# A change to a kernel

A Trainium2 kernel in Tile. Each change is traced through the code before it is run; then its result is given, and at the end why.

## The inputs

From the reference program:

~~~python
kernel_name = 'mk_perceiver_d2_seqx_r4_3895b4'
~~~

The reference program's inputs, by name, type and shape:

~~~text
x: float32 [64, 32, 256]
ctx_1024: float32 [64, 257, 256]
mask_SxS2_ik1: int32 [32, 257]
L0_xattn_Wq: float32 [256, 256]
L0_xattn_bq: float32 [256]
L0_xattn_Wk: float32 [256, 256]
L0_xattn_bk: float32 [256]
L0_xattn_Wv: float32 [256, 256]
L0_xattn_bv: float32 [256]
L0_attn_ln1_g: float32 [256]
L0_attn_ln1_b: float32 [256]
L0_attn_ln2_g: float32 [256]
L0_attn_ln2_b: float32 [256]
L0_attn_time_decay: float32 [256]
L0_attn_time_first: float32 [256]
L0_attn_tm_k: float32 [1, 1, 256]
L0_attn_tm_v: float32 [1, 1, 256]
L0_attn_tm_r: float32 [1, 1, 256]
L0_attn_Wk: float32 [256, 256]
L0_attn_Wv: float32 [256, 256]
L0_attn_Wr: float32 [256, 256]
L0_attn_Wo: float32 [256, 256]
L0_attn_cm_k: float32 [1, 1, 256]
L0_attn_cm_r: float32 [1, 1, 256]
L0_attn_Wck: float32 [1024, 256]
L0_attn_Wcr: float32 [256, 256]
L0_attn_Wcv: float32 [256, 1024]
L0_ffn_Wg: float32 [256, 8]
L0_ffn_We: float32 [8, 256, 256]
L0_ffn_be: float32 [8, 256]
L1_xattn_wq: float32 [256, 256]
L1_xattn_wk: float32 [128, 256]
L1_xattn_wv: float32 [128, 256]
L1_xattn_wo: float32 [256, 256]
L1_xattn_ln_gamma: float32 [256]
L1_xattn_ln_beta: float32 [256]
L1_attn_in_proj_w: float32 [1024, 256]
L1_attn_in_proj_b: float32 [1024]
L1_attn_conv_w: float32 [512, 1, 4]
L1_attn_conv_b: float32 [512]
L1_attn_x_proj_w: float32 [33, 512]
L1_attn_x_proj_b: float32 [33]
L1_attn_A_log: float32 [512, 16]
L1_attn_D: float32 [512]
L1_attn_out_proj_w: float32 [256, 512]
L1_attn_out_proj_b: float32 [256]
L1_attn_ln_gamma: float32 [256]
L1_attn_ln_beta: float32 [256]
L1_ffn_gate_w: float32 [8, 256]
L1_ffn_gate_b: float32 [8]
L1_ffn_rms_w: float32 [8]
L1_ffn_w1: float32 [8, 256, 512]
L1_ffn_b1: float32 [8, 512]
L1_ffn_w2: float32 [8, 512, 256]
L1_ffn_b2: float32 [8, 256]
~~~

## The kernel

This version passes the check below. Parts that the changes do not touch are left out, as marked.

~~~python
from contextlib import ExitStack
import concourse.bass as bass
import concourse.tile as tile
from concourse import mybir
from concourse.masks import make_identity
from concourse._compat import with_exitstack
F32 = mybir.dt.float32
BF16 = mybir.dt.bfloat16
I32 = mybir.dt.int32
AF = mybir.ActivationFunctionType
ALU = mybir.AluOpType
AX = mybir.AxisListType
P = 128
NB, T, S, D = 64, 32, 257, 256
NTOK = NB * T
NT = NTOK // P
NBLK = 4
BT = NTOK // NBLK
NEG = -1.0e9
BIG = -1.0e38
MAGIC = 12582912.0
LN_EPS = 1e-5
RMS_EPS = 1e-6
F32_EPS = 1.1920928955078125e-07
_CHAN = [
# ... lines 26 to 34 left out
CHAN_AT, _n = {}, 0
for _name, _k in _CHAN:
    CHAN_AT[_name] = _n
    _n += _k
NCHAN = _n
class Ctx:
    pass
def _consts(k):
    nc, c = k.nc, k.const
    k.ident = c.tile([P, P], F32, name="ident", tag="ident")
    make_identity(nc, k.ident)
    k.identb = c.tile([P, P], BF16, name="identb", tag="identb")
    nc.vector.tensor_copy(k.identb, k.ident)
    k.ones = c.tile([P, P], F32, name="ones", tag="ones")
    nc.gpsimd.memset(k.ones, 1.0)
    k.eps = {}
    for j, e in enumerate((LN_EPS, RMS_EPS, F32_EPS)):
        k.eps[e] = c.tile([P, 1], F32, name=f"eps{j}", tag=f"eps{j}")
        nc.gpsimd.memset(k.eps[e], e)
    k.bmask = c.tile([P, 4], F32, name="bmask", tag="bmask")
    nc.vector.tensor_reduce(k.bmask, k.ident.rearrange("p (j n) -> p j n", n=32), AX.X, ALU.add)
    k.chan = c.tile([P, NCHAN], F32, name="chan", tag="chan")
    nc.scalar.dma_start(k.chan, k.i["chan"])
def _chan(k, name, j=0):
    at = CHAN_AT[name] + j
    return k.chan[:, at : at + 1]
def _rsqrt(k, out, in_, scale, eps):
    n = in_.shape[0]
    k.nc.scalar.activation(out, in_, AF.Sqrt, bias=k.eps[eps][:n], scale=scale)
    k.nc.vector.reciprocal(out, out)
def _stats(k, tiles, tag):
    nc = k.nc
    mv = k.small.tile([P, 4, 2], F32, name="mv", tag=f"mv{tag}")
    for j, t in enumerate(tiles):
        st = k.small.tile([P, 6], F32, name="st", tag="st")
        nc.vector.bn_stats(st, t)
        nc.vector.bn_aggr(mv[:, j, :], st)
    rstd = k.small.tile([P, 4], F32, name="rstd", tag=f"rstd{tag}")
    _rsqrt(k, rstd, mv[:, :, 1], 1.0, LN_EPS)
    return mv, rstd
def _norm(k, out, x, mv, rstd, j):
    k.nc.vector.tensor_scalar(out, x, mv[:, j, 0:1], rstd[:, j : j + 1], ALU.subtract, ALU.mult)
def _to_channels(k, tiles, evac):
    for c in range(2):
        ps = k.psa.tile([P, BT], F32, name="tps", tag="a")
        for j, t in enumerate(tiles):
            k.nc.tensor.transpose(ps[:, j * P : (j + 1) * P], t[:, c * P : (c + 1) * P], k.ident)
        evac(c, ps)
def _load_w(k, pool, name, nk, n, eng=None):
    t = pool.tile([P, nk, n], F32, name=f"w_{name}", tag=f"w_{name}")
    (eng or k.nc.sync).dma_start(t, k.i[name].rearrange("(k p) n -> p k n", p=P))
    return t
def stage0(k):
    nc, i = k.nc, k.i
    with ExitStack() as es:
        w = es.enter_context(k.tc.tile_pool(name="w0", bufs=1))
        blk = es.enter_context(k.tc.tile_pool(name="blk0", bufs=2))
        ld = es.enter_context(k.tc.tile_pool(name="ld0", bufs=2))
        wk = es.enter_context(k.tc.tile_pool(name="wk0", bufs=2))
# ... lines 94 to 96 left out
        bv = w.tile([1, D], F32, name="bv", tag="bv")
        nc.scalar.dma_start(bv, i["L0_xattn_bv"])
        mask = w.tile([P, S], I32, name="mask", tag="mask")
        for j in range(4):
            nc.scalar.dma_start(mask[32 * j : 32 * j + 32, :], i["mask_SxS2_ik1"])
        off = w.tile([P, S], I32, name="off", tag="off")
        nc.vector.tensor_scalar(off, mask, 0.0, None, ALU.is_equal)
        neg = w.tile([P, S], F32, name="neg", tag="neg")
        nc.gpsimd.memset(neg, NEG)
        for b in range(NBLK):
# ... lines 107 to 109 left out
            for j in range(4):
                t = wk.tile([P, D], F32, name="xn", tag="xn", bufs=4)
                _norm(k, t, xs[j], mv, rstd, j)
                xn.append(t)
            xnT = blk.tile([P, 2, BT], F32, name="xnT", tag="xnT", bufs=1)
            _to_channels(k, xn, lambda c, ps: nc.scalar.copy(xnT[:, c, :], ps))
            qT = blk.tile([P, 2, BT], F32, name="qT", tag="qT", bufs=1)
            for o in range(2):
                ps = k.psa.tile([P, BT], F32, name="qps", tag="a")
# ... lines 119 to 121 left out
            qk = blk.tile([P, 2, BT], F32, name="qk", tag="qk")
            for d in range(2):
                ps = k.psa.tile([P, BT], F32, name="qkps", tag="a")
# ... lines 125 to 127 left out
            qb = k.small.tile([P, 4], F32, name="qb", tag="qb")
            ps = k.psb.tile([P, 4], F32, name="qbps", tag="b")
# ... lines 130 to 136 left out
            for j in range(4):
                g = 4 * b + j
                cT = ld.tile([P, 4, 2, S], F32, name="cT", tag="cT")
                nc.sync.dma_start(cT, i["ctxT"][g])
                cn = ld.tile([P, 4, 2, D], F32, name="cn", tag="cn")
                for e in range(4):
                    nc.sync.dma_start(cn[:, e], i["ctx"][4 * g + e, 0 : 2 * P, :].rearrange("(m p) d -> p m d", p=P))
                cl = ld.tile([4, D], F32, name="cl", tag="cl")
                nc.sync.dma_start(cl, i["ctx"][4 * g : 4 * g + 4, 2 * P, :])
                _quant_ctx(k, cn.rearrange("p e m d -> p (e m) d"), 8, P, k.cq[:, 8 * g : 8 * g + 8, :], k.cdq[:, 8 * g : 8 * g + 8], wk)
                sc = k.psa.tile([P, S], F32, name="sc", tag="a")
                for e in range(4):
                    r = slice(32 * e, 32 * e + 32)
                    for c in range(2):
                        nc.tensor.matmul(
# ... lines 152 to 154 left out
                s = wk.tile([P, S], F32, name="s", tag="s")
                nc.vector.tensor_scalar(s, sc, qb[:, j : j + 1], None, ALU.add)
                nc.vector.copy_predicated(s, off, neg)
                nm = k.small.tile([P, 1], F32, name="nm", tag="nm")
                nc.vector.tensor_reduce(nm, s, AX.X, ALU.max, negate=True)
                sm = k.small.tile([P, 1], F32, name="sm", tag="sm")
                p = wk.tile([P, S], F32, name="p", tag="p")
                nc.scalar.activation(p, s, AF.Exp, bias=nm, accum_out=sm)
                rs = k.small.tile([P, 1], F32, name="rs", tag="rs")
                nc.vector.reciprocal(rs, sm)
                pl = k.small.tile([P, 4], F32, name="pl", tag="pl")
                nc.vector.tensor_scalar(pl, k.bmask, p[:, 2 * P : 2 * P + 1], None, ALU.mult)
                pt_ps = k.psb.tile([P, 3, P], F32, name="pt_ps", tag="b")
                for m in range(2):
                    nc.tensor.transpose(pt_ps[:, m, :], p[:, m * P : (m + 1) * P], k.ident)
                nc.tensor.transpose(pt_ps[0:4, 2, :], pl, k.ident)
                pt = wk.tile([P, 3, P], F32, name="pt", tag="pt")
                nc.scalar.copy(pt[:, 0:2, :], pt_ps[:, 0:2, :])
                nc.scalar.copy(pt[0:4, 2, :], pt_ps[0:4, 2, :])
                av_ps = k.psb.tile([P, D], F32, name="av_ps", tag="b")
                nc.tensor.matmul(av_ps, pt[0:4, 2, :], cl, start=True, stop=False, skip_group_check=True)
                for m in range(2):
                    for e in range(4):
                        r = slice(32 * e, 32 * e + 32)
                        nc.tensor.matmul(av_ps[r, :], pt[:, m, r], cn[:, e, m, :], start=False, stop=m == 1, skip_group_check=True)
                av = wk.tile([P, D], F32, name="av", tag="av")
                nc.scalar.activation(av, av_ps, AF.Copy, scale=rs)
                avT_ps = k.psb.tile([P, 2, P], F32, name="avT_ps", tag="b")
                for c in range(2):
                    nc.tensor.transpose(avT_ps[:, c, :], av[:, c * P : (c + 1) * P], k.ident)
                avT = wk.tile([P, 2, P], F32, name="avT", tag="avT")
                nc.scalar.copy(avT, avT_ps)
                o_ps = k.psb.tile([P, D], F32, name="o_ps", tag="b")
                for c in range(2):
# ... lines 189 to 191 left out
def _quant_ctx(k, src, nt, n, ints, dq, pool):
    nc = k.nc
    ss = k.small.tile([P, 8], F32, name="ss", tag="q_ss")
    for t in range(nt):
        junk = pool.tile([P, D], F32, name="junk", tag="junk", bufs=1)
        nc.scalar.activation(junk[:n], src[:, t, :], AF.Square, accum_out=ss[:n, t : t + 1])
    rr = k.small.tile([P, 8], F32, name="rr", tag="q_rr")
    _rsqrt(k, rr[:n, :nt], ss[:n, :nt], 1.0 / D, RMS_EPS)
    _quant_tail(k, src, nt, n, rr, ints, dq, pool)
def _quant_tail(k, src, nt, n, rr, ints, dq, pool):
    nc = k.nc
    am = k.small.tile([P, 8], F32, name="am", tag="q_am")
    nc.vector.tensor_reduce(am[:n, :nt], src, AX.X, ALU.max, apply_absolute_value=True)
    nc.vector.tensor_tensor(am[:n, :nt], am[:n, :nt], rr[:n, :nt], ALU.mult)
    nc.vector.tensor_scalar(am[:n, :nt], am[:n, :nt], 1e-5, None, ALU.max)
    nc.vector.tensor_scalar(dq, am[:n, :nt], 1.0 / 127.0, None, ALU.mult)
    sc = k.small.tile([P, 8], F32, name="qsc", tag="q_sc")
    nc.vector.reciprocal(sc[:n, :nt], am[:n, :nt])
    nc.vector.tensor_scalar(sc[:n, :nt], sc[:n, :nt], 127.0, None, ALU.mult)
    nc.vector.tensor_tensor(sc[:n, :nt], sc[:n, :nt], rr[:n, :nt], ALU.mult)
    r = pool.tile([P, nt, D], F32, name="r", tag="q_r", bufs=1)
    for t in range(nt):
        nc.vector.tensor_scalar(r[:n, t, :], src[:, t, :], sc[:n, t : t + 1], MAGIC, ALU.mult, ALU.add)
    nc.vector.tensor_scalar(ints, r[:n], MAGIC, 127.0, ALU.subtract, ALU.min)
def _shift_mix(k, pool, hT, names):
    nc = k.nc
    d = pool.tile([P, 2, 16, T], F32, name="d", tag="u")
    nc.vector.tensor_tensor(
        d.rearrange("p c b t -> p (c b) t"),
        hT[:, :, :, 1:].rearrange("p c b t -> p (c b) t"),
        hT[:, :, :, 0:T].rearrange("p c b t -> p (c b) t"),
        ALU.subtract,
    )
    outs = []
    for n in names:
        o = pool.tile([P, 2, 16, T], F32, name="mix", tag="u")
        for c in range(2):
            nc.vector.scalar_tensor_tensor(o[:, c], d[:, c], _chan(k, n, c), hT[:, c, :, 0:T], ALU.mult, ALU.add)
        outs.append(o.rearrange("p c b t -> p c (b t)"))
    return outs
def stage1(k):
    nc, i = k.nc, k.i
    with ExitStack() as es:
        w = es.enter_context(k.tc.tile_pool(name="w1", bufs=1))
        u = es.enter_context(k.tc.tile_pool(name="u1", bufs=9))
        wk = es.enter_context(k.tc.tile_pool(name="wk1", bufs=1))
        wT = {n: _load_w(k, w, f"L0_attn_W{n}T", 2, D) for n in ("k", "v", "r", "o", "cr")}
        wck = _load_w(k, w, "L0_attn_WckT", 2, 4 * D)
        wcv = _load_w(k, w, "L0_attn_WcvT", 8, D)
        wdec = w.tile([P, 2], F32, name="wdec", tag="wdec")
        at = CHAN_AT["L0_attn_time_decay"]
        nc.scalar.activation(wdec, k.chan[:, at : at + 2], AF.Exp)
        nc.vector.tensor_scalar(wdec, wdec, -1.0, None, ALU.mult)
        wt = w.tile([P, 2, 16, T + 1], F32, name="wt", tag="wt")
        nc.gpsimd.memset(wt, BIG)
        for c in range(2):
            nc.vector.tensor_copy(wt[:, c, :, 1:], wdec[:, c : c + 1].unsqueeze(2).to_broadcast([P, 16, T]))
        def padded(name, fill):
            t = w.tile([P, 2, 16, T + 1], F32, name=name, tag=name)
            nc.gpsimd.memset(t, fill)
            return t
        hT, kp = padded("hT", 0.0), padded("kp", BIG)
        e1b, e2b, e2bv, vp = (padded(n, 0.0) for n in ("e1b", "e2b", "e2bv", "vp"))
        def seq(t):
            return t.rearrange("p c b t -> p (c b t)")
        def cur(t):
            return t[:, :, :, 1:].rearrange("p c b t -> p (c b) t")
        def prev(t):
            return t[:, :, :, 0:T].rearrange("p c b t -> p (c b) t")
        def flat(t):
            return t.rearrange("p c b t -> p (c b) t")
        def new(name="u"):
            return u.tile([P, 2, 16, T], F32, name=name, tag="u")
        def new_p(name):
            return u.tile([P, 2, 16, T + 1], F32, name=name, tag="u")
        def project(wname, xT, evac):
            for o in range(2):
                ps = k.psa.tile([P, BT], F32, name="prj", tag="a")
                for c in range(2):
                    nc.tensor.matmul(ps, wT[wname][:, c, o * P : (o + 1) * P], xT[:, c, :], start=c == 0, stop=c == 1)
                evac(o, ps)
        def norm_to(xs, scales, g, b):
            def evac(c, ps):
                nc.scalar.activation(
                    hT[:, c, :, 1:], ps.rearrange("p (b t) -> p b t", t=T), AF.Identity,
                    bias=_chan(k, b, c), scale=_chan(k, g, c),
                )
            hn = []
            for j in range(4):
                t = wk.tile([P, D], F32, name="hn", tag="hn", bufs=4)
                nc.vector.tensor_scalar(t, xs[j], scales[0][:, j, 0:1], scales[1][:, j : j + 1], ALU.subtract, ALU.mult)
                hn.append(t)
            _to_channels(k, hn, evac)
        for b in range(NBLK):
            xs = k.x[4 * b : 4 * b + 4]
            mv, rstd = _stats(k, xs, "1")
            xn = []
            for j in range(4):
                t = wk.tile([P, D], F32, name="xn", tag="xn", bufs=6)
                _norm(k, t, xs[j], mv, rstd, j)
                xn.append(t)
            r2 = k.small.tile([P, 4], F32, name="r2", tag="r2")
            nc.vector.tensor_tensor(r2, rstd, rstd, ALU.mult)
            nc.vector.tensor_tensor(r2, r2, mv[:, :, 1], ALU.mult)
            _rsqrt(k, r2, r2, 1.0, LN_EPS)
            nc.vector.tensor_tensor(r2, r2, rstd, ALU.mult)
            norm_to(xs, (mv, r2), "L0_attn_ln1_g", "L0_attn_ln1_b")
            xk, xv, xr = _shift_mix(k, u, hT, ["L0_attn_tm_k", "L0_attn_tm_v", "L0_attn_tm_r"])
            def seqs(ps):
                return ps.rearrange("p (b t) -> p b t", t=T)
            project("k", xk, lambda o, ps: nc.scalar.copy(kp[:, o, :, 1:], seqs(ps)))
            project("v", xv, lambda o, ps: nc.scalar.copy(vp[:, o, :, 1:], seqs(ps)))
            sr = new("sr")
            project("r", xr, lambda o, ps: nc.scalar.activation(sr[:, o], seqs(ps), AF.Sigmoid))
            pp = new_p("pp")
            nc.vector.tensor_tensor_scan(seq(pp), seq(wt), seq(kp), BIG, ALU.add, ALU.max)
            t1 = new("t1")
            nc.vector.tensor_tensor(flat(t1), prev(pp), cur(wt), ALU.add)
            nc.vector.tensor_tensor(flat(t1), flat(t1), cur(pp), ALU.subtract)
            nc.scalar.activation(cur(e1b), flat(t1), AF.Exp)
            t2 = new("t2")
            nc.gpsimd.tensor_tensor(flat(t2), cur(kp), cur(pp), ALU.subtract)
            nc.scalar.activation(cur(e2b), flat(t2), AF.Exp)
            nc.gpsimd.tensor_tensor(cur(e2bv), cur(e2b), cur(vp), ALU.mult)
            aa, bb = new_p("aa"), new_p("bb")
            nc.vector.tensor_tensor_scan(seq(aa), seq(e1b), seq(e2bv), 0.0, ALU.mult, ALU.add)
            nc.vector.tensor_tensor_scan(seq(bb), seq(e1b), seq(e2b), 0.0, ALU.mult, ALU.add)
            p, e1, e2 = new("p"), new("e1"), new("e2")
            for c in range(2):
                uc = _chan(k, "L0_attn_time_first", c)
                nc.vector.scalar_tensor_tensor(p[:, c], kp[:, c, :, 1:], uc, pp[:, c, :, 0:T], ALU.add, ALU.max)
                nc.vector.scalar_tensor_tensor(e2[:, c], kp[:, c, :, 1:], uc, p[:, c], ALU.add, ALU.subtract)
            nc.gpsimd.tensor_tensor(flat(e1), prev(pp), flat(p), ALU.subtract)
            nc.scalar.activation(e2, e2, AF.Exp)
            nc.scalar.activation(e1, e1, AF.Exp)
            num, den = new("num"), new("den")
            nc.vector.tensor_tensor(flat(den), flat(e1), prev(bb), ALU.mult)
            nc.vector.tensor_tensor(flat(den), flat(den), flat(e2), ALU.add)
            nc.vector.reciprocal(flat(den), flat(den))
            nc.gpsimd.tensor_tensor(flat(e2), flat(e2), cur(vp), ALU.mult)
            nc.vector.tensor_tensor(flat(num), flat(e1), prev(aa), ALU.mult)
            nc.vector.tensor_tensor(flat(num), flat(num), flat(e2), ALU.add)
            nc.gpsimd.tensor_tensor(flat(sr), flat(sr), flat(den), ALU.mult)
            nc.vector.tensor_tensor(flat(num), flat(num), flat(sr), ALU.mult)
            rw = num.rearrange("p c b t -> p c (b t)")
            for j in range(4):
                ps = k.psb.tile([P, D], F32, name="wo", tag="b")
                for c in range(2):
                    nc.tensor.matmul(ps, rw[:, c, j * P : (j + 1) * P], wT["o"][:, c, :], start=c == 0, stop=c == 1)
                nc.vector.tensor_tensor(xn[j], ps, xn[j], ALU.add)
                nc.gpsimd.tensor_tensor(xs[j], xs[j], xn[j], ALU.add)
            mv2, rstd2 = _stats(k, xn, "1b")
            norm_to(xn, (mv2, rstd2), "L0_attn_ln2_g", "L0_attn_ln2_b")
            xk, xr = _shift_mix(k, u, hT, ["L0_attn_cm_k", "L0_attn_cm_r"])
            kk = wk.tile([P, 8, BT], F32, name="kk", tag="kk")
            for h in range(8):
                ps = k.psa.tile([P, BT], F32, name="ck", tag="a")
                for c in range(2):
                    nc.tensor.matmul(ps, wck[:, c, h * P : (h + 1) * P], xk[:, c, :], start=c == 0, stop=c == 1)
                nc.scalar.activation(kk[:, h, :], ps, AF.Relu)
                nc.gpsimd.tensor_tensor(kk[:, h, :], kk[:, h, :], kk[:, h, :], ALU.mult)
            for j in range(4):
                r = slice(j * P, (j + 1) * P)
                ps = k.psb.tile([P, D], F32, name="cr", tag="b")
                for c in range(2):
                    nc.tensor.matmul(ps, xr[:, c, r], wT["cr"][:, c, :], start=c == 0, stop=c == 1)
                sg = wk.tile([P, D], F32, name="sg", tag="sg", bufs=2)
                nc.scalar.activation(sg, ps, AF.Sigmoid)
                ps2 = k.psb.tile([P, D], F32, name="cv", tag="b")
                for h in range(8):
                    nc.tensor.matmul(ps2, kk[:, h, r], wcv[:, h, :], start=h == 0, stop=h == 7)
                nc.vector.tensor_tensor(sg, ps2, sg, ALU.mult)
                nc.gpsimd.tensor_tensor(xs[j], xs[j], sg, ALU.add)
def stage2(k):
    nc, i = k.nc, k.i
    E = 8
    with ExitStack() as es:
        w = es.enter_context(k.tc.tile_pool(name="w2", bufs=1))
        wk = es.enter_context(k.tc.tile_pool(name="wk2", bufs=2))
        wg = _load_w(k, w, "L0_ffn_Wg", 2, E)
        we = w.tile([P, 2, E, D], F32, name="we", tag="we")
        for c in range(2):
            nc.sync.dma_start(we[:, c], i["L0_ffn_We"][:, c * P : (c + 1) * P, :].rearrange("e p d -> p e d"))
        be = w.tile([E, D], F32, name="be", tag="be")
        nc.scalar.dma_start(be, i["L0_ffn_be"])
        before = w.tile([P, E, E], F32, name="before", tag="before")
        nc.gpsimd.memset(before, 0.0)
        for e in range(1, E):
            nc.gpsimd.memset(before[:, e, 0:e], 1.0)
        for b in range(NBLK):
            xs = k.x[4 * b : 4 * b + 4]
            mv, rstd = _stats(k, xs, "2")
            xn = []
            for j in range(4):
                t = wk.tile([P, D], F32, name="xn", tag="xn", bufs=8)
                _norm(k, t, xs[j], mv, rstd, j)
                xn.append(t)
            xT = wk.tile([P, 2, BT], F32, name="xT", tag="xT")
            _to_channels(k, xn, lambda c, ps: nc.scalar.copy(xT[:, c, :], ps))
            lg = k.psb.tile([P, 4, E], F32, name="lg", tag="b")
            for j in range(4):
                for c in range(2):
                    nc.tensor.matmul(lg[:, j, :], xT[:, c, j * P : (j + 1) * P], wg[:, c, :], start=c == 0, stop=c == 1)
            def rows(name):
                return k.small.tile([P, 4], F32, name=name, tag=name)
            def over(t):
                return t.unsqueeze(2).to_broadcast([P, 4, E])
            mx, sm = rows("mx"), rows("sm")
            pr = wk.tile([P, 4, E], F32, name="pr", tag="pr")
            nc.vector.tensor_reduce(mx, lg, AX.X, ALU.max)
            nc.vector.tensor_tensor(pr, lg, over(mx), ALU.subtract)
            nc.scalar.activation(pr, pr, AF.Exp)
            nc.vector.tensor_reduce(sm, pr, AX.X, ALU.add)
            nc.vector.reciprocal(sm, sm)
            nc.vector.tensor_tensor(pr, pr, over(sm), ALU.mult)
            mine = pr.unsqueeze(3).to_broadcast([P, 4, E, E])
            other = pr.unsqueeze(2).to_broadcast([P, 4, E, E])
            gt = wk.tile([P, 4, E, E], F32, name="gt", tag="gt")
            eq = wk.tile([P, 4, E, E], F32, name="eq", tag="eq")
            nc.vector.tensor_tensor(gt, other, mine, ALU.is_gt)
            nc.vector.tensor_tensor(eq, other, mine, ALU.is_equal)
            nc.vector.tensor_tensor(eq, eq, before.unsqueeze(1).to_broadcast([P, 4, E, E]), ALU.mult)
            nc.vector.tensor_tensor(gt, gt, eq, ALU.add)
            rank = wk.tile([P, 4, E], F32, name="rank", tag="rank")
            nc.vector.tensor_reduce(rank, gt, AX.X, ALU.add)
            nc.vector.tensor_scalar(rank, rank, 2.0, None, ALU.is_lt)
            nc.vector.tensor_tensor(pr, pr, rank, ALU.mult)
            nc.vector.tensor_reduce(sm, pr, AX.X, ALU.add)
            nc.vector.reciprocal(sm, sm)
            nc.vector.tensor_tensor(pr, pr, over(sm), ALU.mult)
            gT_ps = k.psb.tile([P, BT], F32, name="gT_ps", tag="b")
            for j in range(4):
                nc.tensor.transpose(gT_ps[0:E, j * P : (j + 1) * P], pr[:, j, :], k.ident)
            gT = wk.tile([E, BT], F32, name="gT", tag="gT")
            nc.scalar.copy(gT, gT_ps[0:E, :])
            for j in range(4):
                r = slice(j * P, (j + 1) * P)
                ps = k.psb.tile([P, D], F32, name="beps", tag="b")
                nc.tensor.matmul(ps, gT[:, r], be, start=True, stop=True)
                nc.vector.tensor_tensor(xs[j], ps, xs[j], ALU.add)
                for e in range(0, E, 2):
                    ps = k.psa.tile([P, 2, D], F32, name="weps", tag="a")
                    for c in range(2):
                        nc.tensor.matmul(ps, xT[:, c, r], we[:, c, e : e + 2, :], start=c == 0, stop=c == 1)
                    for f in range(2):
                        nc.vector.scalar_tensor_tensor(
                            xs[j], ps[:, f, :], pr[:, j, e + f : e + f + 1], xs[j], ALU.mult, ALU.add
                        )
def _weights_quant(k, w, wk):
# ... lines 441 to 443 left out
    for n in ("L1_xattn_wqT", "L1_xattn_wkvT", "L1_xattn_woT"):
        raw[n] = wk.tile([P, 2, D], F32, name=f"raw_{n}", tag="raw", bufs=3)
        nc.sync.dma_start(raw[n], i[n].rearrange("(k p) n -> p k n", p=P))
    sums = wk.tile([P, 4], F32, name="wsums", tag="wsums")
    for j, (_, n, lo, hi) in enumerate(parts):
        nc.vector.tensor_reduce(sums[:, j : j + 1], raw[n][:, :, lo:hi], AX.XY, ALU.add, apply_absolute_value=True)
    tot = k.psb.tile([P, 4], F32, name="wtot", tag="b")
    nc.tensor.matmul(tot, k.ones, sums, start=True, stop=True)
    mw = w.tile([P, 4], F32, name="mw", tag="mw")
    for j, (_, n, lo, hi) in enumerate(parts):
        nc.vector.tensor_scalar(mw[:, j : j + 1], tot[:, j : j + 1], 1.0 / ((hi - lo) * D), 1e-5, ALU.mult, ALU.max)
    sc = wk.tile([P, 4], F32, name="wsc", tag="wsc")
    nc.vector.reciprocal(sc, mw)
    wb = {n: w.tile([P, 2, D], BF16, name=f"b_{n}", tag=f"b_{n}") for n in raw}
    for j, (_, n, lo, hi) in enumerate(parts):
        r = wk.tile([P, 2, D], F32, name="wr", tag="wr")[:, :, 0 : hi - lo]
# ... lines 460 to 463 left out
def stage3(k):
    nc, i = k.nc, k.i
    with ExitStack() as es:
        w = es.enter_context(k.tc.tile_pool(name="w3", bufs=1))
        wk = es.enter_context(k.tc.tile_pool(name="wk3", bufs=2))
        wq, wkv, wo, mw = _weights_quant(k, w, wk)
        gamma = w.tile([P, D], F32, name="gamma", tag="gamma")
        beta = w.tile([P, D], F32, name="beta", tag="beta")
        nc.scalar.dma_start(gamma, i["L1_xattn_ln_gamma"].partition_broadcast(P))
        nc.scalar.dma_start(beta, i["L1_xattn_ln_beta"].partition_broadcast(P))
        half = w.tile([P, 2], F32, name="half", tag="half")
        nc.vector.tensor_reduce(half, k.ident.rearrange("p (i l d) -> p l i d", l=2, d=16), AX.XY, ALU.add)
        diag = w.tile([4, 4, 32], F32, name="diag", tag="diag")
        nc.vector.tensor_copy(diag, k.ident[0:4, 0:4].unsqueeze(2).to_broadcast([4, 4, 32]))
        pick = w.tile([NB, NB, 4], F32, name="pick", tag="pick")
        nc.vector.tensor_copy(pick, k.ident[0:NB, 0:NB].unsqueeze(2).to_broadcast([NB, NB, 4]))
        qsc = w.tile([P, 1], F32, name="qsc", tag="qsc")
        nc.vector.tensor_tensor(qsc, mw[:, 0:1], mw[:, 1:2], ALU.mult)
        nc.vector.tensor_scalar(qsc, qsc, 0.25, None, ALU.mult)
        last = w.tile([NB, 1, D], F32, name="last", tag="last")
        nc.sync.dma_start(last[:, 0, :], i["ctx"][:, 2 * P, :])
        lq = w.tile([NB, 1, D], BF16, name="lq", tag="lq")
        ldq = w.tile([NB, 1], F32, name="ldq", tag="ldq")
        _quant_ctx(k, last, 1, NB, lq, ldq, wk)
        lqT_ps = k.psb.tile([P, 2, NB], BF16, name="lqT_ps", tag="b")
        for c in range(2):
            nc.tensor.transpose(lqT_ps[:, c, :], lq[:, 0, c * P : (c + 1) * P], k.identb[0:NB, 0:NB])
        lqT = w.tile([P, 2, NB], BF16, name="lqT", tag="lqT")
        nc.scalar.copy(lqT, lqT_ps)
        lkv_ps = k.psb.tile([NB, D], F32, name="lkv_ps", tag="b")
        for c in range(2):
            nc.tensor.matmul(lkv_ps, lqT[:, c, :], wkv[:, c, :], start=c == 0, stop=c == 1)
        lkv = w.tile([NB, D], F32, name="lkv", tag="lkv")
        nc.vector.tensor_scalar(lkv, lkv_ps, ldq, None, ALU.mult)
        lkT_ps = k.psb.tile([P, NB], F32, name="lkT_ps", tag="b")
        nc.tensor.transpose(lkT_ps, lkv[:, 0:P], k.ident[0:NB, 0:NB])
        lkT = w.tile([P, NB], F32, name="lkT", tag="lkT")
        nc.scalar.copy(lkT, lkT_ps)
        for b in range(NBLK):
            xs = k.x[4 * b : 4 * b + 4]
            mv, rstd = _stats(k, xs, "3")
            xn = wk.tile([P, 4, D], F32, name="xn", tag="xn")
            for j in range(4):
                _norm(k, xn[:, j, :], xs[j], mv, rstd, j)
            rr = k.small.tile([P, 8], F32, name="rr", tag="q_rr")
# ... lines 509 to 511 left out
            xq = wk.tile([P, 4, D], BF16, name="xq", tag="xq")
            dq = k.small.tile([P, 4], F32, name="dq", tag="dq")
            _quant_tail(k, xn, 4, P, rr, xq, dq, wk)
            nc.vector.tensor_scalar(dq, dq, qsc, None, ALU.mult)
            o4 = wk.tile([P, 4, 4, 2, 2, 16], F32, name="o4", tag="o4")
            for j in range(4):
                g = 4 * b + j
                xqT_ps = k.psb.tile([P, 2, P], BF16, name="xqT_ps", tag="b")
                for c in range(2):
                    nc.tensor.transpose(xqT_ps[:, c, :], xq[:, j, c * P : (c + 1) * P], k.identb)
                xqT = wk.tile([P, 2, P], BF16, name="xqT", tag="xqT")
                nc.scalar.copy(xqT, xqT_ps)
                q_ps = k.psb.tile([P, D], F32, name="q_ps", tag="b")
                for c in range(2):
                    nc.tensor.matmul(q_ps, xqT[:, c, :], wq[:, c, :], start=c == 0, stop=c == 1)
                q = wk.tile([P, D], F32, name="q", tag="q")
                nc.vector.tensor_scalar(q, q_ps, dq[:, j : j + 1], None, ALU.mult)
                qT_ps = k.psb.tile([P, 2, 4, T], F32, name="qT_ps", tag="b")
                for h in range(2):
                    nc.tensor.transpose(qT_ps[:, h].rearrange("p e n -> p (e n)"), q[:, h * P : (h + 1) * P], k.ident)
                qm = wk.tile([P, 4, 2, 2, T], F32, name="qm", tag="qm")
# ... lines 533 to 536 left out
                kT = wk.tile([P, 4, S], F32, name="kT", tag="kT")
                kv = wk.tile([P, 4, 2, D], F32, name="kv", tag="kv")
                for e in range(4):
                    cqT_ps = k.psb.tile([P, 2, 2, P], BF16, name="cqT_ps", tag="b")
# ... lines 541 to 543 left out
                    cqT = wk.tile([P, 2, 2, P], BF16, name="cqT", tag="cqT")
                    nc.scalar.copy(cqT, cqT_ps)
                    for m in range(2):
                        kv_ps = k.psb.tile([P, D], F32, name="kv_ps", tag="b")
# ... lines 548 to 551 left out
                    kT_ps = k.psb.tile([P, 2, P], F32, name="kT_ps", tag="b")
# ... lines 553 to 556 left out
                vl_ps = k.psb.tile([4, 4, P], F32, name="vl_ps", tag="b")
                for e in range(4):
                    nc.tensor.matmul(vl_ps[:, e, :], pick[:, 4 * g + e, :], lkv[:, P : 2 * P], start=True, stop=True)
                vl = wk.tile([4, 4, P], F32, name="vl", tag="vl")
# ... lines 561 to 563 left out
                for e in range(4):
                    p = wk.tile([P, 4, S], F32, name="p", tag="p")
                    nm = k.small.tile([P, 4], F32, name="nm", tag="nm3")
                    sm = k.small.tile([P, 4], F32, name="sm", tag="sm3")
                    for h in range(4):
                        r = slice(32 * h, 32 * h + 32)
                        sc = k.psa.tile([P, S], F32, name="sc", tag="a")
# ... lines 571 to 573 left out
                    rs = k.small.tile([P, 4], F32, name="rs", tag="rs3")
                    nc.vector.reciprocal(rs, sm)
                    nc.vector.tensor_scalar(rs, rs, mw[:, 2:3], None, ALU.mult)
                    pt = wk.tile([P, 2, 4, P], F32, name="pt", tag="pt")
                    for m in range(2):
                        pt_ps = k.psa.tile([P, 4, P], F32, name="pt_ps", tag="a")
# ... lines 580 to 582 left out
                    pl_ps = k.psb.tile([4, P], F32, name="pl_ps", tag="b")
                    nc.tensor.transpose(pl_ps, p[:, :, 2 * P], k.ident)
                    pl = wk.tile([4, P], F32, name="pl", tag="pl")
                    nc.scalar.copy(pl, pl_ps)
                    o_ps = k.psb.tile([P, 4, 2, 16], F32, name="o_ps", tag="b")
# ... lines 588 to 605 left out
            y = wk.tile([P, 4, D], F32, name="y", tag="xn")
# ... lines 607 to 610 left out
            yq = wk.tile([P, 4, D], BF16, name="yq", tag="xq")
            dy = k.small.tile([P, 4], F32, name="dy", tag="dq")
            _quant_ctx(k, y, 4, P, yq, dy, wk)
            nc.vector.tensor_scalar(dy, dy, mw[:, 3:4], None, ALU.mult)
            for j in range(4):
                yqT_ps = k.psb.tile([P, 2, P], BF16, name="yqT_ps", tag="b")
                for c in range(2):
                    nc.tensor.transpose(yqT_ps[:, c, :], yq[:, j, c * P : (c + 1) * P], k.identb)
                yqT = wk.tile([P, 2, P], BF16, name="yqT", tag="xqT")
                nc.scalar.copy(yqT, yqT_ps)
                ps = k.psb.tile([P, D], F32, name="wo_ps", tag="b")
# ... lines 622 to 624 left out
def stage4(k):
    nc, i = k.nc, k.i
    N, C = 16, 4
    with ExitStack() as es:
        w = es.enter_context(k.tc.tile_pool(name="w4", bufs=1))
        wk = es.enter_context(k.tc.tile_pool(name="wk4", bufs=2))
        dram = es.enter_context(k.tc.tile_pool(name="dram4", bufs=2, space=bass.MemoryType.DRAM))
# ... lines 632 to 634 left out
        bx = w.tile([2 * N + 1, 1], F32, name="bx", tag="bx")
        nc.scalar.dma_start(bx, i["L1_attn_x_proj_b"])
        bout = w.tile([1, D], F32, name="bout", tag="bout")
        nc.scalar.dma_start(bout, i["L1_attn_out_proj_b"])
        gamma = w.tile([P, D], F32, name="gamma", tag="gamma")
        beta = w.tile([P, D], F32, name="beta", tag="beta")
        nc.scalar.dma_start(gamma, i["L1_attn_ln_gamma"].partition_broadcast(P))
        nc.scalar.dma_start(beta, i["L1_attn_ln_beta"].partition_broadcast(P))
        A = w.tile([P, C, N], F32, name="A", tag="A")
# ... lines 644 to 647 left out
        for n in range(2):
            t = w.tile([P, C, 16, T], F32, name=f"dA{n}", tag=f"dA{n}")
            nc.gpsimd.memset(t[:, :, :, 0:1], 0.0)
            dA.append(t)
        xpad = w.tile([P, C, 16, T + 3], F32, name="xpad", tag="xpad")
        nc.gpsimd.memset(xpad[:, :, :, 0:3], 0.0)
        for b in range(NBLK):
# ... lines 655 to 657 left out
            for j in range(4):
                t = wk.tile([P, D], F32, name="xn", tag="xn", bufs=6)
                _norm(k, t, xs[j], mv, rstd, j)
                xn.append(t)
            xT = wk.tile([P, 2, BT], F32, name="xT", tag="xT", bufs=1)
            _to_channels(k, xn, lambda c, ps: nc.scalar.copy(xT[:, c, :], ps))
            zs = wk.tile([P, C, BT], F32, name="zs", tag="zs", bufs=1)
            for o in range(8):
                ps = k.psa.tile([P, BT], F32, name="inps", tag="a")
# ... lines 667 to 675 left out
            xc = wk.tile([P, C, 16, T], F32, name="xc", tag="xc")
# ... lines 677 to 686 left out
            ssm_ps = k.psb.tile([2 * N + 1, BT], F32, name="ssm_ps", tag="b")
            for c in range(C):
                nc.tensor.matmul(ssm_ps, wx[:, c, :], xcf[:, c, :], start=c == 0, stop=c == C - 1)
            ssm = wk.tile([2 * N + 1, BT], F32, name="ssm", tag="ssm", bufs=1)
            nc.scalar.activation(ssm, ssm_ps, AF.Identity, bias=bx)
            dt = ssm[2 * N : 2 * N + 1, :]
            sp = wk.tile([2 * N + 1, 4, BT], F32, name="sp", tag="sp", bufs=1)
# ... lines 694 to 703 left out
            rows = dram.tile([2 * N + 1, BT], F32, name="rows", tag="rows")
            nc.scalar.dma_start(rows, ssm)
            dtb = wk.tile([P, BT], F32, name="dtb", tag="dtb")
            nc.sync.dma_start(dtb, rows[2 * N, :].partition_broadcast(P))
            dtx = wk.tile([P, C, BT], F32, name="dtx", tag="dtx", bufs=1)
            nc.vector.tensor_tensor(dtx, xcf, dtb.unsqueeze(1).to_broadcast([P, C, BT]), ALU.mult)
            y = wk.tile([P, C, BT], F32, name="y", tag="y")
# ... lines 711 to 714 left out
            for n in range(N):
                bc = wk.tile([P, 2, BT], F32, name="bc", tag="bc", bufs=3)
# ... lines 717 to 720 left out
                h = wk.tile([P, C, BT], F32, name="h", tag="h", bufs=3)
# ... lines 722 to 728 left out
            for j in range(4):
                ps = k.psb.tile([P, D], F32, name="outps", tag="b")
# ... lines 731 to 740 left out
def stage5(k, out):
    nc, i = k.nc, k.i
    E, H = 8, 32
    with ExitStack() as es:
        w = es.enter_context(k.tc.tile_pool(name="w5", bufs=1))
        wk = es.enter_context(k.tc.tile_pool(name="wk5", bufs=2))
        wg = _load_w(k, w, "L1_ffn_gate_wT", 2, E)
        bg = w.tile([1, E], F32, name="bg", tag="bg")
        nc.scalar.dma_start(bg, i["L1_ffn_gate_b"])
        rms = w.tile([P, E], F32, name="rms", tag="rms")
        nc.scalar.dma_start(rms, i["L1_ffn_rms_w"].partition_broadcast(P))
        b2 = w.tile([E, D], F32, name="b2", tag="b2")
        nc.scalar.dma_start(b2, i["L1_ffn_b2"])
        w1 = w.tile([P, 2, H, P], F32, name="w1", tag="w1")
        w2 = w.tile([P, H, D], F32, name="w2", tag="w2")
# ... lines 756 to 761 left out
        for b in range(NBLK):
# ... lines 763 to 765 left out
            for j in range(4):
                t = wk.tile([P, D], F32, name="xn", tag="xn", bufs=4)
                _norm(k, t, xs[j], mv, rstd, j)
                xn.append(t)
            xT = wk.tile([P, 2, BT], F32, name="xT", tag="xT")
            _to_channels(k, xn, lambda c, ps: nc.scalar.copy(xT[:, c, :], ps))
            lg_ps = k.psa.tile([P, 4, E], F32, name="lg_ps", tag="a")
# ... lines 773 to 776 left out
            def rows(name):
                return k.small.tile([P, 4], F32, name=name, tag=name)
            def over(t):
                return t.unsqueeze(2).to_broadcast([P, 4, E])
            lg = wk.tile([P, 4, E], F32, name="lg", tag="lg")
            sq = wk.tile([P, 4, E], F32, name="sq", tag="sq")
# ... lines 783 to 798 left out
            for j in range(4):
                ps = k.psb.tile([P, D], F32, name="acc", tag="b")
                nc.tensor.matmul(ps, k.ones[0:E, :], b2, start=True, stop=False)
                acc.append(ps)
            def up(h):
                ps = k.psa.tile([P, BT], F32, name="up", tag="a")
                for c in range(2):
                    nc.tensor.matmul(ps, w1[:, c, h, :], xT[:, c, :], start=c == 0, stop=c == 1)
                t = wk.tile([P, BT], F32, name="hid", tag="hid", bufs=4)
                nc.scalar.activation(t, ps, AF.Gelu, bias=_chan(k, "L1_ffn_b1", h))
                return t
            def down(h, t):
                for j in range(4):
                    nc.tensor.matmul(acc[j], t[:, j * P : (j + 1) * P], w2[:, h, :], start=False, stop=h == H - 1)
# ... lines 813 to 817 left out
            for j in range(4):
                o = wk.tile([P, D], F32, name="o", tag="o", bufs=4)
# ... lines 820 to 822 left out
def perceiver_kernel(ctx: ExitStack, tc: tile.TileContext, i: dict, out: bass.AP):
# ... lines 824 to 826 left out
    k.const = ctx.enter_context(tc.tile_pool(name="const", bufs=1))
    k.small = ctx.enter_context(tc.tile_pool(name="small", bufs=3))
    k.psa = ctx.enter_context(tc.tile_pool(name="psa", bufs=4, space=bass.MemoryType.PSUM))
    k.psb = ctx.enter_context(tc.tile_pool(name="psb", bufs=4, space=bass.MemoryType.PSUM))
    xpool = ctx.enter_context(tc.tile_pool(name="x", bufs=1))
    k.x = []
    for t in range(NT):
        xt = xpool.tile([P, D], F32, name=f"x{t}", tag=f"x{t}")
# ... lines 835 to 837 left out
    with tc.tile_pool(name="cq", bufs=1) as cqp:
        k.cq = cqp.tile([P, 8 * NT, D], BF16, name="cq", tag="cq")
        k.cdq = cqp.tile([P, 8 * NT], F32, name="cdq", tag="cdq")
# ... lines 841 to 882 left out
def kernel(**inputs):
# ... lines 884 to 887 left out
    for name, a in _layouts(inputs).items():
        arrays[f"in_{name}_dram"] = a
        args[name] = nc.dram_tensor(f"in_{name}_dram", a.shape, mybir.dt.from_np(a.dtype), kind="ExternalInput").ap()
    out = nc.dram_tensor("out_0_dram", (NTOK, D), F32, kind="ExternalOutput").ap()
# ... lines 892 to 896 left out
~~~

## The check

Each version is built for the chip and then run in the instruction-level simulator with its race detector on. The run must end, and the outputs must be finite and agree with the reference within bounds. A version can fail by a data race, a semaphore race, a deadlock, NaN or inf, wrong values, a read of memory that it has not written, or a refusal by the build. The simulator fills memory that was never written with NaN and refuses most reads of bytes that still belong to an earlier tile. Tile gives a tile its slot at its first write; tiles of one tag take their slots in the order in which the code first writes them, while other ready work may be reordered; a deadlock over slots is found when the kernel is built.

## Change 1, to the kernel above

~~~diff
--- before.py
+++ after.py
@@ -215,7 +215,7 @@
     nc.vector.tensor_scalar(ints, r[:n], MAGIC, 127.0, ALU.subtract, ALU.min)
 def _shift_mix(k, pool, hT, names):
     nc = k.nc
-    d = pool.tile([P, 2, 16, T], F32, name="d", tag="u")
+    d = pool.tile([P, 2, 16, T], F32, name="d", tag="mix")
     nc.vector.tensor_tensor(
         d.rearrange("p c b t -> p (c b) t"),
         hT[:, :, :, 1:].rearrange("p c b t -> p (c b) t"),
@@ -224,7 +224,7 @@
     )
     outs = []
     for n in names:
-        o = pool.tile([P, 2, 16, T], F32, name="mix", tag="u")
+        o = pool.tile([P, 2, 16, T], F32, name="mix", tag="mix")
         for c in range(2):
             nc.vector.scalar_tensor_tensor(o[:, c], d[:, c], _chan(k, n, c), hT[:, c, :, 0:T], ALU.mult, ALU.add)
         outs.append(o.rearrange("p c b t -> p c (b t)"))
@@ -233,7 +233,7 @@
     nc, i = k.nc, k.i
     with ExitStack() as es:
         w = es.enter_context(k.tc.tile_pool(name="w1", bufs=1))
-        u = es.enter_context(k.tc.tile_pool(name="u1", bufs=9))
+        u = es.enter_context(k.tc.tile_pool(name="u1", bufs=12))
         wk = es.enter_context(k.tc.tile_pool(name="wk1", bufs=1))
         wT = {n: _load_w(k, w, f"L0_attn_W{n}T", 2, D) for n in ("k", "v", "r", "o", "cr")}
         wck = _load_w(k, w, "L0_attn_WckT", 2, 4 * D)
@@ -242,35 +242,37 @@
         at = CHAN_AT["L0_attn_time_decay"]
         nc.scalar.activation(wdec, k.chan[:, at : at + 2], AF.Exp)
         nc.vector.tensor_scalar(wdec, wdec, -1.0, None, ALU.mult)
-        wt = w.tile([P, 2, 16, T + 1], F32, name="wt", tag="wt")
-        nc.gpsimd.memset(wt, BIG)
-        for c in range(2):
-            nc.vector.tensor_copy(wt[:, c, :, 1:], wdec[:, c : c + 1].unsqueeze(2).to_broadcast([P, 16, T]))
-        def padded(name, fill):
-            t = w.tile([P, 2, 16, T + 1], F32, name=name, tag=name)
+        at = CHAN_AT["L0_attn_time_first"]
+        uw = w.tile([P, 2], F32, name="uw", tag="uw")
+        nc.vector.tensor_tensor(uw, wdec, k.chan[:, at : at + 2], ALU.add)
+        def padded(name, fill, shape=(16, T + 1)):
+            t = w.tile([P, *shape], F32, name=name, tag=name)
             nc.gpsimd.memset(t, fill)
             return t
-        hT, kp = padded("hT", 0.0), padded("kp", BIG)
-        e1b, e2b, e2bv, vp = (padded(n, 0.0) for n in ("e1b", "e2b", "e2bv", "vp"))
+        wt, kp, e1b, e2b, e2bv = [], [], [], [], []
+        for c in range(2):
+            wt.append(padded(f"wt{c}", BIG))
+            nc.vector.tensor_copy(wt[c][:, :, 1:], wdec[:, c : c + 1].unsqueeze(2).to_broadcast([P, 16, T]))
+            kp.append(padded(f"kp{c}", BIG))
+            e1b.append(padded(f"e1b{c}", 0.0))
+            e2b.append(padded(f"e2b{c}", 0.0))
+            e2bv.append(padded(f"e2bv{c}", 0.0))
+        hTs = [padded(f"hT{n}", 0.0, (2, 16, T + 1)) for n in range(2)]
         def seq(t):
-            return t.rearrange("p c b t -> p (c b t)")
-        def cur(t):
-            return t[:, :, :, 1:].rearrange("p c b t -> p (c b) t")
-        def prev(t):
-            return t[:, :, :, 0:T].rearrange("p c b t -> p (c b) t")
-        def flat(t):
-            return t.rearrange("p c b t -> p (c b) t")
-        def new(name="u"):
-            return u.tile([P, 2, 16, T], F32, name=name, tag="u")
+            return t.rearrange("p b t -> p (b t)")
+        def new(name):
+            return u.tile([P, 16, T], F32, name=name, tag="u")
         def new_p(name):
-            return u.tile([P, 2, 16, T + 1], F32, name=name, tag="u")
-        def project(wname, xT, evac):
-            for o in range(2):
-                ps = k.psa.tile([P, BT], F32, name="prj", tag="a")
-                for c in range(2):
-                    nc.tensor.matmul(ps, wT[wname][:, c, o * P : (o + 1) * P], xT[:, c, :], start=c == 0, stop=c == 1)
-                evac(o, ps)
-        def norm_to(xs, scales, g, b):
+            return u.tile([P, 16, T + 1], F32, name=name, tag="u")
+        def project(wname, xT, o):
+            ps = k.psa.tile([P, 16, T], F32, name="prj", tag="a")
+            for c in range(2):
+                nc.tensor.matmul(
+                    ps.rearrange("p b t -> p (b t)"), wT[wname][:, c, o * P : (o + 1) * P], xT[:, c, :],
+                    start=c == 0, stop=c == 1,
+                )
+            return ps
+        def norm_to(hT, xs, scales, g, b):
             def evac(c, ps):
                 nc.scalar.activation(
                     hT[:, c, :, 1:], ps.rearrange("p (b t) -> p b t", t=T), AF.Identity,
@@ -288,52 +290,51 @@
             xn = []
             for j in range(4):
                 t = wk.tile([P, D], F32, name="xn", tag="xn", bufs=6)
-                _norm(k, t, xs[j], mv, rstd, j)
+                nc.gpsimd.tensor_scalar(t, xs[j], mv[:, j, 0:1], rstd[:, j : j + 1], ALU.subtract, ALU.mult)
                 xn.append(t)
             r2 = k.small.tile([P, 4], F32, name="r2", tag="r2")
             nc.vector.tensor_tensor(r2, rstd, rstd, ALU.mult)
             nc.vector.tensor_tensor(r2, r2, mv[:, :, 1], ALU.mult)
             _rsqrt(k, r2, r2, 1.0, LN_EPS)
             nc.vector.tensor_tensor(r2, r2, rstd, ALU.mult)
-            norm_to(xs, (mv, r2), "L0_attn_ln1_g", "L0_attn_ln1_b")
-            xk, xv, xr = _shift_mix(k, u, hT, ["L0_attn_tm_k", "L0_attn_tm_v", "L0_attn_tm_r"])
-            def seqs(ps):
-                return ps.rearrange("p (b t) -> p b t", t=T)
-            project("k", xk, lambda o, ps: nc.scalar.copy(kp[:, o, :, 1:], seqs(ps)))
-            project("v", xv, lambda o, ps: nc.scalar.copy(vp[:, o, :, 1:], seqs(ps)))
-            sr = new("sr")
-            project("r", xr, lambda o, ps: nc.scalar.activation(sr[:, o], seqs(ps), AF.Sigmoid))
-            pp = new_p("pp")
-            nc.vector.tensor_tensor_scan(seq(pp), seq(wt), seq(kp), BIG, ALU.add, ALU.max)
-            t1 = new("t1")
-            nc.vector.tensor_tensor(flat(t1), prev(pp), cur(wt), ALU.add)
-            nc.vector.tensor_tensor(flat(t1), flat(t1), cur(pp), ALU.subtract)
-            nc.scalar.activation(cur(e1b), flat(t1), AF.Exp)
-            t2 = new("t2")
-            nc.gpsimd.tensor_tensor(flat(t2), cur(kp), cur(pp), ALU.subtract)
-            nc.scalar.activation(cur(e2b), flat(t2), AF.Exp)
-            nc.gpsimd.tensor_tensor(cur(e2bv), cur(e2b), cur(vp), ALU.mult)
-            aa, bb = new_p("aa"), new_p("bb")
-            nc.vector.tensor_tensor_scan(seq(aa), seq(e1b), seq(e2bv), 0.0, ALU.mult, ALU.add)
-            nc.vector.tensor_tensor_scan(seq(bb), seq(e1b), seq(e2b), 0.0, ALU.mult, ALU.add)
-            p, e1, e2 = new("p"), new("e1"), new("e2")
+            hT = hTs[0]
+            norm_to(hT, xs, (mv, r2), "L0_attn_ln1_g", "L0_attn_ln1_b")
+            xk, xv, xr = _shift_mix(k, wk, hT, ["L0_attn_tm_k", "L0_attn_tm_v", "L0_attn_tm_r"])
+            rw = wk.tile([P, 2, BT], F32, name="rw", tag="rw", bufs=2)
             for c in range(2):
                 uc = _chan(k, "L0_attn_time_first", c)
-                nc.vector.scalar_tensor_tensor(p[:, c], kp[:, c, :, 1:], uc, pp[:, c, :, 0:T], ALU.add, ALU.max)
-                nc.vector.scalar_tensor_tensor(e2[:, c], kp[:, c, :, 1:], uc, p[:, c], ALU.add, ALU.subtract)
-            nc.gpsimd.tensor_tensor(flat(e1), prev(pp), flat(p), ALU.subtract)
-            nc.scalar.activation(e2, e2, AF.Exp)
-            nc.scalar.activation(e1, e1, AF.Exp)
-            num, den = new("num"), new("den")
-            nc.vector.tensor_tensor(flat(den), flat(e1), prev(bb), ALU.mult)
-            nc.vector.tensor_tensor(flat(den), flat(den), flat(e2), ALU.add)
-            nc.vector.reciprocal(flat(den), flat(den))
-            nc.gpsimd.tensor_tensor(flat(e2), flat(e2), cur(vp), ALU.mult)
-            nc.vector.tensor_tensor(flat(num), flat(e1), prev(aa), ALU.mult)
-            nc.vector.tensor_tensor(flat(num), flat(num), flat(e2), ALU.add)
-            nc.gpsimd.tensor_tensor(flat(sr), flat(sr), flat(den), ALU.mult)
-            nc.vector.tensor_tensor(flat(num), flat(num), flat(sr), ALU.mult)
-            rw = num.rearrange("p c b t -> p c (b t)")
+                kc, e1bc, e2bc, e2bvc = kp[c], e1b[c], e2b[c], e2bv[c]
+                nc.scalar.copy(kc[:, :, 1:], project("k", xk, c))
+                v = new("v")
+                nc.scalar.copy(v, project("v", xv, c))
+                sr = new("sr")
+                nc.scalar.activation(sr, project("r", xr, c), AF.Sigmoid)
+                pp = new_p("pp")
+                nc.vector.tensor_tensor_scan(seq(pp), seq(wt[c]), seq(kc), BIG, ALU.add, ALU.max)
+                q = new("q")
+                nc.vector.scalar_tensor_tensor(q, kc[:, :, 1:], uc, pp[:, :, 0:T], ALU.add, ALU.subtract)
+                t1, t2, e1, e2 = new("t1"), new("t2"), new("e1"), new("e2")
+                nc.vector.tensor_scalar(t1, q, uw[:, c : c + 1], 0.0, ALU.subtract, ALU.max)
+                nc.vector.tensor_scalar(t2, q, uw[:, c : c + 1], 0.0, ALU.subtract, ALU.min)
+                nc.scalar.activation(e1bc[:, :, 1:], t1, AF.Exp, scale=-1.0)
+                nc.scalar.activation(e2bc[:, :, 1:], t2, AF.Exp)
+                nc.gpsimd.tensor_tensor(e2bvc[:, :, 1:], e2bc[:, :, 1:], v, ALU.mult)
+                nc.vector.tensor_scalar(e1, q, 0.0, None, ALU.max)
+                nc.vector.tensor_scalar(e2, q, 0.0, None, ALU.min)
+                nc.scalar.activation(e1, e1, AF.Exp, scale=-1.0)
+                nc.scalar.activation(e2, e2, AF.Exp)
+                aa, bb = new_p("aa"), new_p("bb")
+                nc.vector.tensor_tensor_scan(seq(bb), seq(e1bc), seq(e2bc), 0.0, ALU.mult, ALU.add)
+                nc.vector.tensor_tensor_scan(seq(aa), seq(e1bc), seq(e2bvc), 0.0, ALU.mult, ALU.add)
+                num, den = new("num"), new("den")
+                nc.vector.tensor_tensor(den, e1, bb[:, :, 0:T], ALU.mult)
+                nc.vector.tensor_tensor(den, den, e2, ALU.add)
+                nc.vector.reciprocal(den, den)
+                nc.gpsimd.tensor_tensor(e2, e2, v, ALU.mult)
+                nc.vector.tensor_tensor(num, e1, aa[:, :, 0:T], ALU.mult)
+                nc.vector.tensor_tensor(num, num, e2, ALU.add)
+                nc.gpsimd.tensor_tensor(sr, sr, den, ALU.mult)
+                nc.vector.tensor_tensor(rw[:, c].rearrange("p (b t) -> p b t", t=T), num, sr, ALU.mult)
             for j in range(4):
                 ps = k.psb.tile([P, D], F32, name="wo", tag="b")
                 for c in range(2):
@@ -341,8 +342,9 @@
                 nc.vector.tensor_tensor(xn[j], ps, xn[j], ALU.add)
                 nc.gpsimd.tensor_tensor(xs[j], xs[j], xn[j], ALU.add)
             mv2, rstd2 = _stats(k, xn, "1b")
-            norm_to(xn, (mv2, rstd2), "L0_attn_ln2_g", "L0_attn_ln2_b")
-            xk, xr = _shift_mix(k, u, hT, ["L0_attn_cm_k", "L0_attn_cm_r"])
+            hT = hTs[1]
+            norm_to(hT, xn, (mv2, rstd2), "L0_attn_ln2_g", "L0_attn_ln2_b")
+            xk, xr = _shift_mix(k, wk, hT, ["L0_attn_cm_k", "L0_attn_cm_r"])
             kk = wk.tile([P, 8, BT], F32, name="kk", tag="kk")
             for h in range(8):
                 ps = k.psa.tile([P, BT], F32, name="ck", tag="a")
~~~

### Trace

1. The hunks in order.
   - `_shift_mix`: `d` moves from `tag="u"` to `tag="mix"`.
   - `_shift_mix`: `o` moves from `tag="u"` to `tag="mix"`.
   - `u1` goes from 9 to 12 buffers. `wk1` is a context line.
   - Setup: `uw` is new. `wt`, `kp`, `e1b`, `e2b` and `e2bv` become per-channel lists of [P, 16, 33]. `hTs` holds two tiles and `vp` goes. `project` returns its PSUM tile and `norm_to` takes `hT`.
   - Block body: `xn` is normed on gpsimd. `_shift_mix` gets `wk`. `rw` is new (`bufs=2`). The recurrence runs per channel with `q`, `t1`, `t2`, `e1`, `e2`.
   - Second norm: `hT = hTs[1]`, and `_shift_mix(k, wk, hT, ...)`.

2. Setup. `uw` is written by `nc.vector.tensor_tensor(uw, wdec, k.chan[:, at : at + 2], ALU.add)` after `wdec` has been negated, so it holds w + u. The two columns match the use `_chan(k, "L0_attn_time_first", c)` for c = 0, 1. Every padded tile is memset whole before `[:, :, 1:]` is overwritten. The pad column is therefore written for kp (BIG), wt (BIG) and the zero-filled tiles. No unwritten read arises here.

3. Arithmetic of the rewritten recurrence. `q` = k + u − pp_prev. `q - uw` = k − w − pp_prev. With pp = max(pp_prev + w, k), the old e1b is exp(min(0, −(q − uw))), which is `exp(-max(q - uw, 0))`. The old e2b is exp(min(0, q − uw)). The same identities hold for e1 and e2 with q alone. At t = 0, pp_prev is the pad, BIG = -1e38, so q is about 1e38. That is finite in fp32, `exp(-1e38)` gives 0 and `exp(0)` gives 1. At the pad the scan adds BIG + BIG = -2e38, still finite, and the max with BIG restores BIG. Do values go wrong or infinite? No: the formulas agree with the removed ones.

4. Operands. `gpsimd.tensor_scalar(t, xs[j], mv..., rstd...)` has SBUF operands only, so the rule that GpSimd cannot access PSUM is kept. The other gpsimd lines read `e2bc`, `v`, `e2`, `sr` and `den`, all SBUF. The PSUM reads `nc.scalar.copy(kc[:, :, 1:], project(...))` and the Sigmoid are on ScalarE, which the Trainium skill's PSUM page lists as able to read PSUM. Each [P, 16, 32] fp32 tile is 2048 bytes, one bank, and the psa tag keeps four.

5. Tag `u` over one c trip. First writes come in the order v, sr, pp, q, t1, t2, e1, e2, aa/bb, num/den, which is twelve tiles for twelve slots. For c = 1 the new `v` takes the slot of some c = 0 tile that has been released; each of those has its last reader earlier in the code, as the old `v` has in `nc.gpsimd.tensor_tensor(e2, e2, v, ALU.mult)`. Nothing in the c = 0 trip waits on c = 1, so this tag turns over.

6. Space. The w1 padded tiles were 7 × 4224 = 29568 bytes. Now there are 10 × 2112 + 2 × 4224 = 29568. `u1` drops from 9 × 4224 = 38016 to 12 × 2112 = 25344. `wk1` gains `mix` and `rw`. `rw` is 2 × 4096, and `mix` is 4096 for each slot it has. The slot count comes from the pool: `wk = es.enter_context(k.tc.tile_pool(name="wk1", bufs=1))`, and neither `pool.tile` call in `_shift_mix` passes `bufs`. So `mix` has one slot, and the net change is about −384 bytes plus the tiny `uw`. Space is not the obstacle.

7. Tag `mix` with that one slot, b = 0, first call with three names. Can d and o live together?
   - `d` is first written by `nc.vector.tensor_tensor(d..., ALU.subtract)` and takes slot 0.
   - The n = "L0_attn_tm_k" trip creates `o`, also tag "mix". Its first write is `nc.vector.scalar_tensor_tensor(o[:, c], d[:, c], _chan(k, n, c), hT[:, c, :, 0:T], ALU.mult, ALU.add)` with c = 0.
   - That instruction needs slot 0 for `o`, and slot 0 frees only when `d` is released, which depends on all accessors of `d`.
   - The accessors of `d` include this same instruction, then its c = 1 twin, and then the four for "tm_v" and "tm_r".
   - So the write to `o` waits for a release that waits for that write. No reordering of other work breaks this, because the cycle passes through one instruction.

8. Does the old arrangement explain why this did not arise? With `u` at nine slots, `d` and three mixes took four distinct ones. In the new call the pool argument changed from `u` to `wk`, so those slots are gone. Other `wk` tiles that need several copies pass their own count (`xn` with `bufs=6`, `hn` with `bufs=4`, `sg` and `rw` with `bufs=2`), while `mix` passes none.

9. Even apart from `d`, a second cycle stands. `xk`, `xv` and `xr` are all written inside `_shift_mix` before any `project` call. The `tm_v` tile would need the slot of `xk`, whose readers are the later `project("k", xk, c)` matmuls, for c = 0 and c = 1. The c = 1 read of `xk` comes after the c = 0 reads of `xv` and `xr`. The second-norm call, with `d` and two mixes, repeats the fault.

10. Remaining places. `hTs[0]` and `hTs[1]` are full tiles with zero pads, written at `[:, c, :, 1:]` for both c before use. `rw` is written for c = 0 and c = 1 before the `wo` matmuls read `rw[:, c, j * P : (j + 1) * P]`. Both are sound. Parts of `perceiver_kernel` are left out, but the slot count of `wk1` is printed.

11. Weighing. The arithmetic, operands, `u` slots and space hold. The single-slot tag `mix` makes the first write of `o` wait on the release of `d`, which that same instruction reads. This happens on every schedule, at the first block, and is found when the slots are assigned during the build. The forecast is a deadlock over slots.

Verdict before the run: it deadlocks (chance of passing: 3 in 100).

### Result

The version deadlocked.

~~~text
DeadlockException: Deadlock detected!
Tile mix_2097 (needed by I-2098, InstTensorScalarPtr from kernel.py::229) is waiting for a slot of tag 'mix' (without tag= or offset=, a tile's tag is its name) of pool 'wk1' (bufs=1); all of that tag's slots are held by d_2095.
If the tiles on a line above must be live at the same time, raise bufs= for their tag or give some of them another tag.
  line 894, in kernel: with tile.TileContext(nc) as tc:
~~~

## Trying a fix

Step 7 found this fault: `d_2095` holds the only slot (bufs=1) of tag `mix` in `wk1`, and `mix_2097` waits for it at I-2098. Step 9's `xk`, `xv`, `xr` need three more; paying for them with surplus `u` slots keeps SBUF no fuller than before.

~~~diff
--- before.py
+++ after.py
@@ -216,5 +216,5 @@
 def _shift_mix(k, pool, hT, names):
     nc = k.nc
-    d = pool.tile([P, 2, 16, T], F32, name="d", tag="mix")
+    d = pool.tile([P, 2, 16, T], F32, name="d", tag="rw", bufs=2)
     nc.vector.tensor_tensor(
         d.rearrange("p c b t -> p (c b) t"),
@@ -225,5 +225,5 @@
     outs = []
     for n in names:
-        o = pool.tile([P, 2, 16, T], F32, name="mix", tag="mix")
+        o = pool.tile([P, 2, 16, T], F32, name="mix", tag="mix", bufs=3)
         for c in range(2):
             nc.vector.scalar_tensor_tensor(o[:, c], d[:, c], _chan(k, n, c), hT[:, c, :, 0:T], ALU.mult, ALU.add)
@@ -234,5 +234,5 @@
     with ExitStack() as es:
         w = es.enter_context(k.tc.tile_pool(name="w1", bufs=1))
-        u = es.enter_context(k.tc.tile_pool(name="u1", bufs=12))
+        u = es.enter_context(k.tc.tile_pool(name="u1", bufs=8))
         wk = es.enter_context(k.tc.tile_pool(name="wk1", bufs=1))
         wT = {n: _load_w(k, w, f"L0_attn_W{n}T", 2, D) for n in ("k", "v", "r", "o", "cr")}
~~~

Three `mix` slots hold `xk`, `xv`, `xr`; `d` takes one of the two equal-sized `rw` slots and dies before `rw` is written. `u1` peaks at seven live tiles when `den` is written (`v`, `sr`, `e1`, `e2`, `bb`, `aa`, `den`), under eight. Against the passing kernel, `mix` and `rw` add 20480 bytes, `uw` about 32, and `u1` drops 21120, so space should fit. The risk left is a hidden fault in the untested recurrence. Chance of passing: 88 in 100.

The patched version passed the check.

The run confirms that with `d` on `rw` and three `mix` slots the tiles fit, that eight `u` slots suffice, and that the rewritten recurrence holds within the bounds; it was not run on a chip. The patch cures the fault. It gives up four of the change's twelve `u` slots, and `d` now shares the two slots of `rw`, so less work may overlap. No run tested a hunk alone. Both `_shift_mix` calls are covered.

## Why change 1 failed

The rule that decides the case is that tiles of one tag in one pool that must be live together need as many slots. It comes from the code and from the way Tile gives slots, and the message states it. An instruction that first writes one tile of a tag and reads another needs both slots at once.

Before the change these tiles were under `tag="u"` in `u1` with `bufs=9`, which protected them.

On a chip. The build stops while the instructions are being ordered, so no program exists and nothing reaches a chip.

The trace in hindsight. The forecast was right, and step 7 decided it.

Step 3 is partly false: "At the pad the scan adds BIG + BIG" holds only for the first of the 16 pads in each row of a channel tile, where the scan starts from BIG. At the other 15 the running value is an ordinary number, and adding BIG gives about -1e38, so the max still returns about BIG.

Step 9's second cycle was never reached by the failing run. The patched version avoids it with three `mix` slots for `xk`, `xv` and `xr`, while `d` has a slot of `rw`. The failing build stopped before the new `q` arithmetic could run; the patched version ran it and agreed with the reference, as step 3 forecast. The deciding step rested on no left-out line.

To carry over. When a helper's tiles move to another pool or tag, take each tag's slot count from the tile call's own `bufs`, or from the new pool's `bufs` where the call passes none. Compare it with the tiles of that tag that must be live at once, up to the last reads of the tiles that the helper returns. Count an input tile of the same tag that the output's own instruction reads.
